# A change to a kernel

A Trainium2 kernel in raw Bass. Each change is traced through the code before it is run; then its result is given, and at the end why.

## The inputs

From the reference program:

~~~python
kernel_name = 'mk_dlrm_tower_d1_rec_r8_01dc1e'
~~~

The reference program's inputs, by name, type and shape:

~~~text
dense_ctx: float32 [1024, 16]
ids: int32 [1024, 32]
tbl_0: float32 [125000, 16]
tbl_1: float32 [1250, 16]
tbl_2: float32 [1000, 16]
tbl_3: float32 [125000, 16]
tbl_4: float32 [125000, 16]
tbl_5: float32 [1250, 16]
tbl_6: float32 [12500, 16]
tbl_7: float32 [1250, 16]
tbl_8: float32 [1000, 16]
tbl_9: float32 [1000, 16]
tbl_10: float32 [1250, 16]
tbl_11: float32 [125000, 16]
tbl_12: float32 [1250, 16]
tbl_13: float32 [12500, 16]
tbl_14: float32 [1250, 16]
tbl_15: float32 [1250, 16]
tbl_16: float32 [1000, 16]
tbl_17: float32 [1000, 16]
tbl_18: float32 [12500, 16]
tbl_19: float32 [125000, 16]
tbl_20: float32 [125000, 16]
tbl_21: float32 [1250, 16]
tbl_22: float32 [125000, 16]
tbl_23: float32 [125000, 16]
tbl_24: float32 [12500, 16]
tbl_25: float32 [125000, 16]
tbl_26: float32 [125000, 16]
tbl_27: float32 [125000, 16]
tbl_28: float32 [12500, 16]
tbl_29: float32 [125000, 16]
tbl_30: float32 [12500, 16]
tbl_31: float32 [1000, 16]
W_top1: float32 [272, 512]
b_top1: float32 [512]
W_top2: float32 [512, 256]
b_top2: float32 [256]
W_top3: float32 [256, 1]
L0_rec_W0: float32 [128, 1024]
L0_rec_b0: float32 [128]
L0_rec_W1: float32 [128, 2048]
L0_rec_b1: float32 [128]
L0_rec_W2: float32 [128, 2048]
L0_rec_b2: float32 [128]
~~~

## The kernel

This version passes the check below. Parts that the changes do not touch are left out, as marked.

~~~python
from contextlib import ExitStack
import concourse.bass as bass
from concourse import mybir
ALU = mybir.AluOpType
AXIS = mybir.AxisListType
ACT = mybir.ActivationFunctionType
F32 = mybir.dt.float32
F32R = mybir.dt.float32r
I32 = mybir.dt.int32
U32 = mybir.dt.uint32
P = 128
FIELDS = 32
EMBED = 16
HALF = 64
QUAD = 4
COLS = QUAD * P
TILES_PER_BLOCK = EMBED // QUAD
ITEM = 2
GROUP = 4
CHUNKS = FIELDS * HALF // P
GROUPS = CHUNKS // GROUP
ITEMS = CHUNKS // ITEM
XROWS = FIELDS + FIELDS // 2
# ... lines 24 to 29 left out
TOP1, TOP2 = 512, 256
def number(t):
    return TILES_PER_BLOCK * t[0] + t[1]
# ... lines 33 to 36 left out
TAIL = (0, -1)
SLOT = [(1, 0), (1, 1), (2, 0), (1, 2), (2, 1), (1, 3), (0, 0), (2, 2), TAIL, (1, 4), (0, 1),
        (2, 3), (1, 5), (2, 4), (1, 6), (2, 5), (1, 7), (2, 6), (2, 7)]
EARLY = {-1: [TAIL, (0, 0), (0, 1)],
         0: [(1, 0), (1, 1), (0, 0), (1, 2), TAIL, (1, 3), (0, 1), (1, 4), (1, 5), (1, 6), (1, 7)]}
TURN_AFTER = {-1: (0, 1), 0: (1, 4)}
START = 2
WHOLE, BY_POOL, BY_DVE = range(3)
SPLIT = (BY_POOL, BY_DVE)
# ... lines 46 to 54 left out
def kind_of(item, last):
    if item[0] < 2 or item == WHOLE2:
        return WHOLE
    return BY_DVE if last and item in LAST_BY_DVE else BY_POOL
# ... lines 59 to 66 left out
def of_kind(items, kind, last=False):
    return [x for x in items if x != TAIL and kind_of(x, last) == kind]
class Plan:
    def __init__(self, tiles):
        self.tiles = tiles
        self.steady = [len(of_kind(SLOT, kind)) for kind in (WHOLE, *SPLIT)]
        assert all(TILES_PER_BLOCK * n % ring == 0 for n, ring in zip(self.steady, RING))
    def items(self, s):
        return slot_items(number(s), self.tiles) if isinstance(s[0], int) else SLOT
    def is_last(self, s):
        return isinstance(s[0], int) and number(s) == self.tiles
    def kind(self, s, item):
        return kind_of(item, self.is_last(s))
    def before(self, kind, n):
        return sum(len(of_kind(slot_items(m, self.tiles), kind)) for m in range(-1, n))
    def rank(self, s, item):
        return of_kind(self.items(s), self.kind(s, item), self.is_last(s)).index(item)
    def entry(self, s, item):
        kind = self.kind(s, item)
        if isinstance(s[0], int):
            return self.before(kind, number(s)) + self.rank(s, item)
        return TILES_PER_BLOCK * self.steady[kind] * s[0] + self.before(kind, s[1]) + self.rank(s, item)
    def place(self, s, item, ring):
        kind = self.kind(s, item)
        if isinstance(s[0], int):
            return self.entry(s, item) % ring[kind]
        return (self.before(kind, s[1]) + self.rank(s, item)) % ring[kind]
def dlrm_tower(nc, dense_ctx, ids, tables, w_top1, b_top1, w_top2, b_top2, w_top3,
# ... lines 95 to 97 left out
    TILES = BLOCKS * TILES_PER_BLOCK
    assert len(tables) == FIELDS
    plan = Plan(TILES)
    LAST0, LAST1, LAST2 = (0, GROUP // ITEM - 1), (1, ITEMS - 1), (2, ITEMS - 1)
    with ExitStack() as ctx:
        def sb(name, shape, dt=F32):
            return ctx.enter_context(nc.sbuf_tensor(name, shape, dt))
        def sb_at(name, shape, dt=F32):
            size = BYTES
            for n in shape[1:]:
                size *= n
            tensor = sb(name, shape, dt)
            return tensor, nc.sbuf_base - size
        def over(name, shape, dt, address):
            return nc.alloc_sbuf_tensor_at(name, shape, dt, offset=address)
        def ps(name, shape):
            return ctx.enter_context(nc.psum_tensor(name, shape, F32))
        def sem(name):
            return ctx.enter_context(nc.semaphore(name))
# ... lines 117 to 124 left out
        wt_dense_parts = sb("wt_dense_parts", [P, TOP1], F32R)
        ident = sb("ident", [P, P])
        bias0 = sb("bias0", [P, 1])
        bias1 = sb("bias1", [P, 1])
        bias_kept = sb("bias_kept", [P, 1])
        bias_last = sb("bias_last", [P, 1])
        neg_last = sb("neg_last", [P, 1])
        last_tiles = sb("last_tiles", [P, 1])
        bt1 = sb("bt1", [P, TOP1 // P])
        bt2 = sb("bt2", [P, TOP2 // P])
        ids_sb = sb("ids_sb", [P, BLOCKS, FIELDS], I32)
        ids_now = sb("ids_now", [P, FIELDS], I32)
        emb, emb_at = sb_at("emb", [P, FIELDS, EMBED])
        looked_up = sb("looked_up", [P, FIELDS, EMBED])
# ... lines 139 to 145 stand in the diff
        tail_high, tail_high_at = sb_at("tail_high", [P, COLS], F32R)
        tail_parts, tail_parts_at = sb_at("tail_parts", [P, COLS], F32R)
        high = [None] + [[sb(f"high{kind}{r}", [P, ITEM, COLS], F32R) for r in range(RING[kind])]
                         for kind in SPLIT]
        unsplit, low = [None], [None]
        for kind in SPLIT:
            unsplit.append([])
            low.append([])
            for r in range(RING[kind]):
                raw, raw_at = sb_at(f"unsplit{kind}{r}", [P, ITEM, COLS])
                unsplit[kind].append(raw)
                low[kind].append(over(f"low{kind}{r}", [P, ITEM, COLS], F32R, raw_at))
        kept = [sb(f"kept{p}", [P, COLS]) for p in range(KEPT)]
        acc_kept = sb("acc_kept", [P, COLS])
        acc_last = sb("acc_last", [P, COLS])
        z_kept, z_kept_at = sb_at("z_kept", [P, batch])
# ... lines 162 to 168 stand in the diff
        wt1_high = over("wt1_high", WT, F32R, shifted_at + 2 * TOP1 * BYTES)
        wt2 = over("wt2", WT, F32, emb_at)
        wt2_low = over("wt2_low", WT, F32R, emb_at)
        wt2_high = over("wt2_high", WT, F32R, four_times_at)
        hidden1 = over("hidden1", [P, 2 * TOP1 // P, TOP1], F32, spread_at[0])
        hidden1_low = over("hidden1_low", [P, 2 * TOP1 // P, TOP1], F32R, spread_at[0])
        hidden1_high = over("hidden1_high", [P, 2 * TOP1 // P, TOP1], F32R, spread_at[0] + 2 * TOP1 // P * TOP1 * BYTES)
        y0 = ps("y0", [P, COLS])
        y1 = ps("y1", [P, COLS])
        y2 = [ps(f"y2_{p}", [P, COLS]) for p in range(2)]
        h0 = [ps(f"h0_{p}", [P, COLS]) for p in range(2)]
        h1 = ps("h1", [P, COLS])
        xT = ps("xT", [P, COLS])
        prep = [bank[:, :].rearrange("p (a b) -> p a b", b=P) for bank in y2]
        s_ids = sem("s_ids")
        s_w0 = sem("s_w0")
        s_w1 = sem("s_w1")
        s_w2 = sem("s_w2")
        s_ordered = sem("s_ordered")
        s_dense = sem("s_dense")
        s_biases = sem("s_biases")
        s_wt1 = sem("s_wt1")
# ... lines 191 to 197 stand in the diff
        s_turned = sem("s_turned")
        s_stored = sem("s_stored")
        s_w_high = sem("s_w_high")
        s_tail_w = sem("s_tail_w")
        s_clear = sem("s_clear")
        s_denseT = sem("s_denseT")
        s_dense_high = sem("s_dense_high")
        s_dense_parts = sem("s_dense_parts")
        s_now = sem("s_now")
        s_block = sem("s_block")
        s_looked = sem("s_looked")
        s_emb = sem("s_emb")
        s_four = sem("s_four")
        s_xT = sem("s_xT")
        s_xrows = sem("s_xrows")
        s_xcols = sem("s_xcols")
        s_unwrapped = sem("s_unwrapped")
        s_rotated = sem("s_rotated")
# ... lines 216 to 228 stand in the diff
        s_h0 = sem("s_h0")
        s_h1 = sem("s_h1")
        s_kept0 = sem("s_kept0")
        s_kept1 = sem("s_kept1")
        s_sum_kept = sem("s_sum_kept")
        s_sum2 = sem("s_sum2")
        s_z = sem("s_z")
        s_top_high = sem("s_top_high")
        s_top_low = sem("s_top_low")
        s_hidden_low = sem("s_hidden_low")
        s_top = sem("s_top")
        s_relu = sem("s_relu")
        s_row = sem("s_row")
        s_out = sem("s_out")
        flat = lambda ap: ap.rearrange("p a b -> p (a b)")
        w1_raw = flat(spread[0][:, 0:6, :])
        w2_raw = flat(spread[0][:, 6:12, :])
        w0_raw = flat(spread[0][:, 12:14, :])
        w0_wide = flat(spread[1][:, 9:13, :])
        w0_dist = flat(spread[0][:, 14:16, :])
        w_turned = [flat(prod[r][:, :, :]) for r in range(4)]
        dense_wide = flat(spread[1][:, 0:2, :]).rearrange("p (n c) -> p n c", c=P)
# ... lines 251 to 259 stand in the diff
                     (2, 0, 0): xT, (2, 0, 1): y0, (2, 1, 0): xT, (2, 1, 1): y0,
                     (3, 0, 0): y2[0], (3, 1, 0): y2[1]}
        PREP_GROUPS = 2 + 2 * GROUPS
        block = ctx.enter_context(nc.Block())
        @block.sync
        def _(sp):
            sp.dma_start(ids_sb[:, :, :], ids.rearrange("(n p) f -> p n f", p=P)).then_inc(s_ids, 16)
            sp.dma_start(w0_raw, w0[:, :]).then_inc(s_w0, 16)
            ALL, MORE = FIELDS * HALF, (CHUNKS + WRAP - FIELDS) * HALF
            for to, of in ((slice(0, ALL), slice(0, ALL)), (slice(ALL, ALL + MORE), slice(0, MORE))):
                sp.dma_start(w1_raw[0:HALF, to], w1[HALF:P, of]).then_inc(s_w1, 16)
                sp.dma_start(w1_raw[HALF:P, to], w1[0:HALF, of]).then_inc(s_w1, 16)
            for to, of in ((slice(0, ALL), slice(0, ALL)), (slice(ALL, ALL + MORE), slice(0, MORE))):
                sp.dma_start(w2_raw[:, to], w2[:, of]).then_inc(s_w2, 16)
            for to, of in ((bias0[HALF:P, :], b0[HALF:P]), (bias1[0:HALF, :], b1[HALF:P]),
                           (bias_kept[0:HALF, :], b0[0:HALF]), (bias_kept[HALF:P, :], b1[0:HALF]),
                           (bias_last[:, :], b2)):
                sp.dma_start(to, of.rearrange("(p a) -> p a", a=1)).then_inc(s_biases, 16)
            def store_x(t):
                sp.wait_ge(s_xrows, number(t) + 1)
                sp.dma_start(xcols[number(t)], xrows[:, :]).then_inc(s_xcols, 16)
            def load_shifted(t):
                x = xcols[number(t)]
# ... lines 283 to 294 stand in the diff
                if not (isinstance(t[0], int) and number(t) < 2):
                    item = (2, GROUP // ITEM * (g + 1) - 1)
                    sp.wait_ge(s_made[plan.kind(after(t, -1), item)], plan.entry(after(t, -1), item) + 1)
                sp.dma_start(spread[k % 2][:, GROUP * g:GROUP * (g + 1), :],
                             bass.AP(x.tensor, x.offset + GROUP * g * COLS,
                                     [[2 * COLS, P // RUN], [0, RUN], [1, GROUP * COLS]])
                             ).then_inc(s_spread[k % 2][g], 16)
            def load_factors(t):
                store_x(t)
                load_shifted(t)
                load_spread(after(t, -1), GROUPS - 1)
                for g in range(GROUPS - 1):
                    load_spread(t, g)
            sp.wait_ge(s_clear, 2)
            for a in range(P // COPY):
                lanes = slice(COPY * a, COPY * a + DENSE)
                sp.dma_start(dense_wide[:, :, lanes], dense_ctx.rearrange("(n p) c -> p n c", p=P)).then_inc(s_dense, 16)
                sp.dma_start(wt_dense[lanes, :], w_top1[2 * P:2 * P + DENSE, :]).then_inc(s_dense, 16)
            sp.dma_start(wt3[:, :], w_top3.rearrange("(c p) n -> p (c n)", p=P), allow_slow_non_contiguous=True).then_inc(s_top_b, 16)
            sp.dma_start(bt1[:, :], b_top1.rearrange("(c p) -> p c", p=P), allow_slow_non_contiguous=True).then_inc(s_top_b, 16)
            sp.dma_start(bt2[:, :], b_top2.rearrange("(c p) -> p c", p=P), allow_slow_non_contiguous=True).then_inc(s_top_b, 16)
            sp.wait_ge(s_stored, PREP_GROUPS)
            store_x((0, 0))
            sp.wait_ge(s_xcols, 16)
# ... lines 319 to 322 left out
            sp.wait_ge(s_dense_parts, 1)
            sp.wait_ge(s_first, 2 * len(FIRST_ORDER))
            sp.wait_ge(s_xcols, 16 * 2)
# ... lines 326 to 333 left out
            with sp.Fori(0, BLOCKS - 1) as i:
# ... lines 335 to 338 left out
            sp.wait_ge(s_made[WHOLE], plan.entry((BLOCKS - 1, TILES_PER_BLOCK - 2), LAST0) + 1)
            sp.dma_start(wt1[:, :].rearrange("p (c n) -> p c n", n=TOP1),
                         w_top1[0:2 * P, :].rearrange("(c p) n -> p c n", p=P)).then_inc(s_wt1, 16)
            sp.wait_ge(s_four, TILES)
            sp.dma_start(wt2[:, :].rearrange("p (c n) -> p c n", n=TOP2),
                         w_top2.rearrange("(c p) n -> p c n", p=P)).then_inc(s_wt2, 16)
            for n in range(2):
                sp.wait_ge(s_row, n + 1)
                sp.dma_start(out.rearrange("b a -> a b")[:, TOP1 * n:TOP1 * (n + 1)],
                             y_rows[n][0:1, :]).then_inc(s_out, 16)
            sp.wait_ge(s_out, 32)
        @block.gpsimd
        def _(pool):
            pool.memset(ident[:, :], 0.0).then_inc(s_ones, 1)
# ... lines 353 to 359 stand in the diff
                pool.wait_ge(s_now, b + 1)
                pool.sem_inc(s_block, 1)
            def begin(b):
                pool.wait_ge(s_looked, 16 * FIELDS * b)
                pool.wait_ge(s_emb, b)
                next_ids(b)
            def look_up(f):
                pool.indirect_dma_start(
                    out=looked_up[:, f, :], out_offset=None, in_=tables[f][:, :],
                    in_offset=bass.IndirectOffsetOnAxis(ap=ids_now[:, f:f + 1].bitcast(U32), axis=0),
                ).then_inc(s_looked, 16)
            def split_low(s, item):
                e, kind = plan.entry(s, item), BY_POOL
                pool.wait_ge(s_high[kind], e + 1)
                r = plan.place(s, item, RING)
                pool.tensor_tensor(low[kind][r][:, :, :], unsplit[kind][r][:, :, :],
                                   high[kind][r][:, :, :].bitcast(F32), ALU.subtract).then_inc(s_low[kind], 1)
# ... lines 377 to 383 stand in the diff
                b = s[0] + (s[1] + 2) // TILES_PER_BLOCK + 1
                left = list(range(FIELDS // TILES_PER_BLOCK)) if not isinstance(b, int) or b < BLOCKS else []
                items = plan.items(s)
                mine = of_kind(items, BY_POOL, plan.is_last(s))
                def look_up_some(count):
                    for _ in range(count):
                        if left:
                            look_up(FIELDS // TILES_PER_BLOCK * quarter + left.pop(0))
                look_up_some(LOOKUPS_FIRST[quarter > 0])
                for n, item in enumerate(mine):
                    split_low(s, item)
                    if TAIL in items and item == (2, 2):
# ... lines 396 to 421 left out
        def _(pe):
# ... lines 423 to 428 left out
            def turn_dense():
                pe.wait_ge(s_dense, 16 * 2 * P // COPY)
                for b in range(BLOCKS):
                    last = pe.transpose((y0, y1)[b // GROUP][:, P * (b % GROUP):P * (b % GROUP + 1)], dense_wide[:, b, :],
# ... lines 433 to 435 left out
            pe.wait_ge(s_sym, 10)
            turn(0, GROUP, P, lambda c: w0_dist[:, P * c:P * (c + 1)])
            turn(1, 1, P, lambda c: w0_dist[:, P * GROUP:P * (GROUP + 1)])
            for g in range(2 * GROUPS):
                if g == GROUPS:
                    turn_dense()
                pe.wait_ge(s_ordered, g // 2 + 1)
                if g >= GROUPS:
                    for _ in range(IDLE_TURNS):
                        pe.transpose(xT[:, 0:P], ident[:, :], ident[:, :])
                turn(2 + g, GROUP, P, lambda c: w_turned[g // 2][:, P * (GROUP * (g % 2) + c):P * (GROUP * (g % 2) + c + 1)])
            pe.wait_ge(s_stored, PREP_GROUPS)
            with pe.Fori(0, IDLE_LOOPS):
                for _ in range(IDLE_TURNS):
                    pe.transpose(xT[:, 0:P], ident[:, :], ident[:, :])
            def turn_x(t):
                pe.wait_ge(s_four, number(t) + 1)
# ... lines 453 to 458 stand in the diff
                last.then_inc(s_xT, 1)
            def accumulator(s, layer):
                return y2[(s[1] - 1) % 2] if layer == 2 else (y0, y1)[layer]
            def begin_layer(s, layer):
                if layer == 0:
                    pe.wait_ge(s_kept0, number(s) + 1)
                elif layer == 1:
                    pe.wait_ge(s_kept1, number(s))
                elif not isinstance(s[0], int) or number(s) >= 2:
                    pe.wait_ge(s_sum2, number(s) - 2 + 1)
            def multiply(s, item):
# ... lines 470 to 473 left out
                e, kind = plan.entry(s, item), plan.kind(s, item)
                if kind == WHOLE:
                    z = prod[plan.place(s, item, RING)]
# ... lines 477 to 479 left out
                        last = pe.matmul(y[:, :], w, z[:, c, :], start=(n == 0 and c == 0),
                                         stop=(item in (LAST0, LAST1) and c == ITEM - 1))
                    last.then_inc(s_used[kind], 1)
                else:
                    z = high[kind][plan.place(s, item, RING)]
                    pe.wait_ge(s_high[kind], e + 1)
                    for c in range(ITEM):
                        for w in (w2T_high, w2T_low):
                            pe.matmul(y[:, :], w[:, ITEM * n + c, :], z[:, c, :],
                                      start=(n == 0 and c == 0 and w is w2T_high), stop=False)
            def multiply_low(s, item):
# ... lines 491 to 496 stand in the diff
                z = low[kind][plan.place(s, item, RING)]
                pe.wait_ge(s_low[kind], plan.entry(s, item) + 1)
                for c in range(ITEM):
                    last = pe.matmul(accumulator(s, layer)[:, :], w2T_high[:, ITEM * n + c, :],
                                     z[:, c, :], start=False, stop=(item == LAST2 and c == ITEM - 1))
                last.then_inc(s_used[kind], 1)
            def slot(s, between={}):
                items = plan.items(s)
                nxt = after(s, 2)
                turn_after = (2, 4) if (2, 4) in items else TURN_AFTER.get(number(s))
                waiting = None
                for item in items:
                    if item != TAIL:
# ... lines 510 to 512 left out
                    waiting = item if item == TAIL or plan.kind(s, item) != WHOLE else None
                    if item in between:
                        first_unit(between[item])
                    if item == turn_after and (not isinstance(s[0], int) or number(nxt) < TILES):
# ... lines 517 to 519 left out
                        turn_x(nxt)
                if waiting:
                    multiply_low(s, waiting)
            turn_x((0, 0))
            pe.wait_ge(s_dense_parts, 1)
            def turn_rotated(t, n, c):
                pe.wait_ge(s_rotated, len(FIRST_ORDER) * t + n + 1)
                for e in range(QUAD):
                    last = pe.transpose(first_shifted[t][c][:, P * e:P * (e + 1)], rotated[t][c][:, P * e:P * (e + 1)],
                                        ident[:, :])
                last.then_inc(s_first, 1)
            for n, c in enumerate(FIRST_ORDER):
# ... lines 532 to 538 stand in the diff
            with pe.Fori(0, BLOCKS - 1) as i:
                for k in range(START, START + TILES_PER_BLOCK):
                    slot((i, k))
            def three_passes(y, w_high, w_low, z_high, z_low, start=False, stop=False):
                pe.matmul(y, w_high, z_high, start=start, stop=False)
                pe.matmul(y, w_low, z_high, start=False, stop=False)
                return pe.matmul(y, w_high, z_low, start=False, stop=stop)
            def top1(unit, col):
                _, n, m = unit
                rows = slice(TOP1 * n, TOP1 * (n + 1))
                cols = slice(TOP1 * col + P * m, TOP1 * col + P * (m + 1))
                return three_passes(unit_bank[unit][:, :], wt1_high[:, cols], wt1_low[:, cols],
                                    z_high[n][col][:, :], z_low[col][:, rows], stop=(col == 1))
            def top1_dense(unit):
                _, n, m = unit
                pe.matmul(unit_bank[unit][:, :], wt_dense_parts[:, P * m:P * (m + 1)],
                          dense_parts[:, TOP1 * n:TOP1 * (n + 1)], start=True, stop=False)
            def top2(unit):
                _, n, m = unit
                pe.wait_ge(s_hidden_low, TOP1 // P * (n + 1))
# ... lines 559 to 561 left out
                for c in range(TOP1 // P):
                    cols = slice(TOP2 * c + P * m, TOP2 * c + P * (m + 1))
                    of = TOP1 // P * n + c
                    last = three_passes(unit_bank[unit][:, :], wt2_high[:, cols], wt2_low[:, cols],
                                        hidden1_high[:, of, :], hidden1_low[:, of, :],
                                        start=(c == 0), stop=(c == TOP1 // P - 1))
                last.then_inc(s_top, 1)
            def top3(unit):
                _, n, _ = unit
# ... lines 571 to 588 left out
            pe.wait_ge(s_made[plan.kind((BLOCKS - 1, TILES_PER_BLOCK), LAST2)],
                       plan.entry((BLOCKS - 1, TILES_PER_BLOCK), LAST2) + 1)
# ... lines 591 to 607 left out
        @block.scalar
        def _(act):
            TOP_HIGH_AFTER = {(TILES - 1, (2, 2)): (0, 1), (TILES - 1, (2, 3)): (2,), (TILES - 1, (2, 4)): (3,),
                              (TILES, (2, 4)): (4,)}
            RELU_AFTER = {(TILES, (2, 3)): (1, 0, 0), (TILES, (2, 5)): (1, 0, 1), (TILES, (2, 7)): (1, 0, 2)}
            for r, (raw, s_w, landed) in enumerate(((w1_raw, s_w1, 64), (w1_raw, s_w1, 64), (w2_raw, s_w2, 32), (w2_raw, s_w2, 32))):
                act.wait_ge(s_w, landed)
                for half in range(2):
                    first = (2 * GROUP * (r % 2) + CHUNKS * half) * HALF
                    last = act.copy(w_turned[r].rearrange("p (c h i j) -> p h c i j", h=2, i=HALF // RUN, j=RUN)[:, half],
                                    bass.AP(raw.tensor, raw.offset + first,
# ... lines 619 to 625 stand in the diff
            act.wait_ge(s_dense, 16 * 2 * P // COPY)
            act.copy(wt_dense_parts[:, :], wt_dense).then_inc(s_dense_high, 1)
            def take_rows(t):
                b = t[0] + t[1] // TILES_PER_BLOCK
                act.wait_ge(s_looked, 16 * FIELDS * (b + 1))
                act.copy(emb[:, :, :], looked_up[:, :, :]).then_inc(s_emb, 1)
            def repeat_fields(t):
                q = t[1] % TILES_PER_BLOCK
                act.wait_ge(s_emb, t[0] + t[1] // TILES_PER_BLOCK + 1)
                act.wait_ge(s_xT, number(t))
                act.copy(four_times[:, :, :, :],
                         emb[:, :, QUAD * q:QUAD * (q + 1)].rearrange("p f e -> p e f").unsqueeze(2).to_broadcast(
                             [P, QUAD, GROUP, FIELDS])).then_inc(s_four, 1)
            def take_x(t):
                act.wait_ge(s_xT, number(t) + 1)
                act.wait_ge(s_xcols, 16 * number(t))
                act.copy(xrows[:, :], xT[0:XROWS, :]).then_inc(s_xrows, 1)
            def go_on(h, y, half, bias, s_h):
                lanes = slice(half * HALF, half * HALF + HALF)
                for to in (slice(0, HALF), slice(HALF, P)):
                    last = act.activation(h[to, :], y[lanes, :], ACT.Relu, bias=bias[lanes, :])
                last.then_inc(s_h, 1)
            def keep(t, y, half, s_kept):
                lanes = slice(half * HALF, half * HALF + HALF)
                act.activation(kept[t[1] % KEPT][lanes, :], y[lanes, :], ACT.Relu,
                               bias=bias_kept[lanes, :]).then_inc(s_kept, 1)
            def split_high(s, item):
                e, kind = plan.entry(s, item), plan.kind(s, item)
                act.wait_ge(s_made[kind], e + 1)
                r = plan.place(s, item, RING)
                act.copy(high[kind][r][:, :, :], unsplit[kind][r][:, :, :]).then_inc(s_high[kind], 1)
            def next_h0(s):
                act.wait_ge(s_used[WHOLE], plan.entry(s, LAST0) + 1)
                go_on(h0[(s[1] + 1) % 2], y0, 1, bias0, s_h0)
                if not isinstance(s[0], int) or number(s) >= 2:
                    act.wait_ge(s_sum_kept, number(s) - 1)
                keep(after(s, 1), y0, 0, s_kept0)
            def slot(s):
                items = plan.items(s)
                nxt = after(s, 2)
                more = not isinstance(s[0], int) or number(nxt) < TILES
                ready_after = (2, 2) if (2, 2) in items else (0, 0)
                h0_after = (2, 4) if (2, 4) in items else None
# ... lines 669 to 678 stand in the diff
                        for part in TOP_HIGH_AFTER[number(s), item]:
                            top_high(part)
                    if isinstance(s[0], int) and (number(s), item) in RELU_AFTER:
                        if item == (2, 3):
                            act.wait_ge(s_top_b, 3 * 16)
                        relu(RELU_AFTER[number(s), item])
                    if more and item == x_after:
                        take_x(nxt)
                    if item == h0_after and LAST0 in items:
                        next_h0(s)
                    if more and item == ready_after:
                        if nxt[1] % TILES_PER_BLOCK == 0:
# ... lines 691 to 696 left out
                if LAST1 in items:
                    act.wait_ge(s_used[WHOLE], plan.entry(s, LAST1) + 1)
                    if LAST2 in items:
                        act.wait_ge(s_made[plan.kind(s, LAST2)], plan.entry(s, LAST2) + 1)
                    go_on(h1, y1, 0, bias1, s_h1)
                    keep(s, y1, 1, s_kept1)
            def top_high(part):
                n, col = part // 4, part % 4 % 2
                if part in (0, 1, 4):
                    act.wait_ge(s_tail_used, TILES)
                if part in (0, 1):
                    copy = act.copy(z_high[0][col][:, :], (z_kept, z_last)[col][:, 0:TOP1])
                elif part == 2:
                    act.wait_ge(s_wt1, 16)
                    copy = act.copy(wt1_high[:, :], wt1[:, :])
                elif part == 3:
                    act.wait_ge(s_wt2, 16)
                    act.wait_ge(s_xT, TILES)
                    act.wait_ge(s_xcols, 16 * TILES)
                    copy = act.copy(wt2_high[:, :], wt2[:, :])
                else:
                    act.wait_ge(s_z, 2 * BLOCKS + col)
                    copy = act.copy(z_high[1][col][:, :], (z_kept, z_last)[col][:, TOP1:2 * TOP1])
                copy.then_inc(s_top_high, 1)
            def relu(unit):
                layer, n, m = unit
                act.wait_ge(s_top, units_to(unit))
                bank = unit_bank[unit][:, :]
                if layer == 1:
                    of = TOP1 // P * n + m
                    act.activation(hidden1[:, of, :], bank, ACT.Relu, bias=bt1[:, m:m + 1])
                    act.activation(hidden1_high[:, of, :], bank, ACT.Relu, bias=bt1[:, m:m + 1]).then_inc(s_relu, 1)
                else:
                    act.activation(prod[2 * n + m][:, 0, :], bank, ACT.Relu, bias=bt2[:, m:m + 1]).then_inc(s_relu, 1)
            take_rows((0, 0))
            repeat_fields((0, 0))
            take_x((0, 0))
# ... lines 734 to 744 stand in the diff
                slot((0, k))
            with act.Fori(0, BLOCKS - 1) as i:
                for k in range(START, START + TILES_PER_BLOCK):
                    slot((i, k))
            for k in range(START, TILES_PER_BLOCK + 1):
                slot((BLOCKS - 1, k))
            relu((1, 0, 3))
            top_high(5)
            for unit in UNITS[UNITS.index((1, 0, 3)) + 1:]:
                if unit[0] < 3:
                    relu(unit)
        @block.vector
        def _(dve):
            dve.memset(dense_wide, 0.0).then_inc(s_clear, 1)
            dve.memset(wt_dense, 0.0).then_inc(s_clear, 1)
            wide = w0_wide.rearrange("p (f g) -> p f g", g=2 * FIELDS)
            raw = w0_raw.rearrange("p (f g) -> p f g", g=FIELDS)
            dve.wait_ge(s_w0, 16)
            for n in range(2):
                dve.tensor_tensor(wide[:, :, FIELDS * n:FIELDS * (n + 1)], raw, raw.rearrange("p f g -> p g f"),
                                  ALU.add).then_inc(s_sym, 1)
            dve.wait_ge(s_sym, 2)
# ... lines 767 to 781 stand in the diff
            dve.tensor_copy(w0_dist[:, FIELDS * (H + 1):FIELDS * (H + GROUP)].rearrange("p (a f) -> p a f", f=FIELDS),
                            once.unsqueeze(1).to_broadcast([P, GROUP - 1, FIELDS])).then_inc(s_sym, 1)
            homes = [w0T[:, :, :], w0T_tail[:, :]]
            homes += [w1T[:, GROUP * g:GROUP * (g + 1), :] for g in range(GROUPS)]
            homes += [w2T_high[:, GROUP * g:GROUP * (g + 1), :] for g in range(GROUPS)]
            lows = {2 + GROUPS + g: w2T_low[:, GROUP * g:GROUP * (g + 1), :] for g in range(GROUPS)}
            def dense_low():
                dve.wait_ge(s_dense_high, 1)
                for lanes in (slice(COPY, 2 * COPY), slice(3 * COPY, P)):
                    for n, bank in enumerate((y0, y1)):
                        rows = slice(TOP1 * n, TOP1 * (n + 1))
                        dve.tensor_tensor(dense_parts[lanes, rows], bank[lanes, :], dense_parts[lanes, rows].bitcast(F32),
                                          ALU.subtract)
                dve.tensor_tensor(wt_dense_parts[HALF:P, :], wt_dense[HALF:P, :], wt_dense_parts[HALF:P, :].bitcast(F32),
                                  ALU.subtract).then_inc(s_dense_parts, 1)
            for n, home in enumerate(homes):
# ... lines 798 to 809 left out
                elif n in lows:
# ... lines 811 to 819 left out
            dve.tensor_scalar(neg_last[:, :], bias_last[:, :], -1.0, None, ALU.mult).then_inc(s_neg, 1)
            dve.tensor_scalar(last_tiles[:, :], bias_last[:, :], float(TILES_PER_BLOCK), None, ALU.mult).then_inc(s_neg, 1)
            dve.wait_ge(s_neg, 2)
            dve.wait_ge(s_stored, PREP_GROUPS)
            dve.sem_inc(s_sum2, 1)
            dve.sem_inc(s_z, 1)
            def rotate(t):
                unwrapped_rows = unwrapped[t].rearrange("p (e w) -> p e w", w=XROWS)
                for to, fields in ((slice(0, FIELDS), FIELDS), (slice(FIELDS, XROWS), XROWS - FIELDS)):
                    dve.tensor_copy(unwrapped_rows[:, :, to], emb[:, 0:fields, QUAD * t:QUAD * (t + 1)].rearrange(
                        "p f e -> p e f")).then_inc(s_unwrapped, 1)
# ... lines 831 to 854 stand in the diff
                    if n == 0:
                        dve.wait_ge(s_h0, number(t) + 1)
                    if n % (GROUP // ITEM) == 0:
                        dve.wait_ge(s_spread[t[1] % 2][n // (GROUP // ITEM)], 16 * uses_of_parity(t))
                if item == (2, 0):
                    dve.wait_ge(s_h1, number(t) + 1)
                e, kind = plan.entry(s, item), plan.kind(s, item)
                if not isinstance(e, int) or e >= RING[kind]:
                    dve.wait_ge(s_used[kind], e - RING[kind] + 1)
                r = plan.place(s, item, RING)
                z = prod[r][:, :, :] if kind == WHOLE else unsplit[kind][r][:, :, :]
                dve.tensor_tensor(z, x[:, ITEM * n:ITEM * (n + 1), :],
                                  b[:, :].unsqueeze(1).to_broadcast([P, ITEM, COLS]), ALU.mult).then_inc(s_made[kind], 1)
            def split_low(s, item):
                e, kind = plan.entry(s, item), BY_DVE
                dve.wait_ge(s_high[kind], e + 1)
                r = plan.place(s, item, RING)
                dve.tensor_tensor(low[kind][r][:, :, :], unsplit[kind][r][:, :, :],
                                  high[kind][r][:, :, :].bitcast(F32), ALU.subtract).then_inc(s_low[kind], 1)
            def first_of_block(t, col):
# ... lines 875 to 877 left out
                if not isinstance(b, int) or b > 0:
# ... lines 879 to 889 left out
            def add_last(t):
                dve.wait_ge(s_used[plan.kind(after(t, 1), LAST2)], plan.entry(after(t, 1), LAST2) + 1)
                y = y2[t[1] % 2]
# ... lines 893 to 899 left out
            def fold(acc, z, t):
                b = t[0] + t[1] // TILES_PER_BLOCK
                dve.tensor_reduce(z[:, bass.ds(P * b, P)], acc[:, :].rearrange("p (e b) -> p b e", b=P),
# ... lines 903 to 914 left out
            def top_low(part):
# ... lines 916 to 920 left out
                else:
                    rows = slice(TOP1 * n, TOP1 * (n + 1))
                    dve.tensor_tensor(z_low[col][:, rows], (z_kept, z_last)[col][:, rows],
                                      z_high[n][col][:, :].bitcast(F32), ALU.subtract).then_inc(s_top_low, 1)
            def hidden_low(unit):
                _, n, m = unit
                dve.wait_ge(s_relu, units_to(unit, (1, 2)))
                of = TOP1 // P * n + m
                dve.tensor_tensor(hidden1_low[:, of, :], hidden1[:, of, :], hidden1_high[:, of, :].bitcast(F32),
                                  ALU.subtract).then_inc(s_hidden_low, 1)
            def slot(s):
# ... lines 932 to 938 stand in the diff
                    waiting = item if mine else None
                    if s[1] >= START and item == ADD_KEPT_AFTER:
                        add_kept(after(s, -2))
                    if s[1] >= START and item == FOLD_KEPT_AFTER:
                        fold_kept(after(s, -2))
                    if plan.is_last(s) and item == (2, 0):
                        add_kept(after(s, -2))
                    if plan.is_last(s) and item == (2, 3):
                        add_kept(after(s, -1))
                        fold_kept(after(s, -1))
                    if item == (2, 3) and s[1] >= START:
                        add_last(after(s, -2))
                    if isinstance(s[0], int) and (number(s), item) in TOP_LOW_AFTER:
                        for part in TOP_LOW_AFTER[number(s), item]:
                            top_low(part)
                    if isinstance(s[0], int) and (number(s), item) in HIDDEN_AFTER:
# ... lines 955 to 974 left out
            for m in range(TOP1 // P):
# ... lines 976 to 980 left out
def kernel(**inputs):
# ... lines 982 to 993 left out
    xcols = nc.dram_tensor("xcols", (tiles, XROWS, COLS), F32, kind="Internal").ap()
# ... lines 995 to 1000 left out
~~~

## The check

Each version is built for the chip and then run in the instruction-level simulator with its race detector on. The run must end, and the outputs must be finite and agree with the reference within bounds. A version can fail by a data race, a semaphore race, a deadlock, NaN or inf, wrong values, a read of memory that it has not written, or a refusal by the build. The simulator fills memory that was never written with NaN and refuses most reads of bytes that still belong to an earlier tile. The race detector takes semaphore waits and drains, with what follows from them, as order. Queue order serves between TensorE's matmuls and transposes, except in the row-tile case below; on another engine it does not order a compute instruction's write after an earlier compute instruction's read, whatever the distance. It also counts as data races, when nothing orders them, two engines on one PSUM bank and 32-partition quadrant, reads included; two matmuls from different row tiles of one tiling mode into one bank and quadrant; and two Pool instructions in which different Q7 cores both read or both write the same 16 partitions, the cores being counted from each operand's start partition. A wait on an engine's compute instruction covers its earlier compute instructions. Most reads of SBUF or PSUM bytes last written under another tensor's name are refused, padding included.

## Change 1, to the kernel above

~~~diff
--- before.py
+++ after.py
@@ -139,7 +139,7 @@
         four_times, four_times_at = sb_at("four_times", [P, QUAD, GROUP, FIELDS])
         xrows = sb("xrows", [XROWS, COLS])
         shifted, shifted_at = sb_at("shifted", [P, GROUP, COLS])
-        shifted_tail, shifted_tail_at = sb_at("shifted_tail", [P, COLS])
+        _, spare_at = sb_at("spare", [P, COLS])
         spread, spread_at = zip(*[sb_at(f"spread{p}", [P, CHUNKS, COLS]) for p in range(2)])
         prod = [sb(f"prod{r}", [P, ITEM, COLS]) for r in range(RING[WHOLE])]
         tail, tail_at = sb_at("tail", [P, COLS])
@@ -162,7 +162,7 @@
         z_last, z_last_at = sb_at("z_last", [P, batch])
         z_low = [over("z_kept_low", [P, batch], F32R, z_kept_at), over("z_last_low", [P, batch], F32R, z_last_at)]
         z_high = [[over("z_high00", [P, TOP1], F32R, tail_at), over("z_high01", [P, TOP1], F32R, tail_high_at)],
-                  [over("z_high10", [P, TOP1], F32R, tail_parts_at), over("z_high11", [P, TOP1], F32R, shifted_tail_at)]]
+                  [over("z_high10", [P, TOP1], F32R, tail_parts_at), over("z_high11", [P, TOP1], F32R, spare_at)]]
         WT = [P, 2 * TOP1]
         wt1 = over("wt1", WT, F32, shifted_at)
         wt1_low = over("wt1_low", WT, F32R, shifted_at)
@@ -191,7 +191,6 @@
         s_wt2 = sem("s_wt2")
         s_top_b = sem("s_top_b")
         s_ones = sem("s_ones")
-        s_zero = sem("s_zero")
         s_ident = sem("s_ident")
         s_neg = sem("s_neg")
         s_sym = sem("s_sym")
@@ -216,13 +215,12 @@
         s_first = sem("s_first")
         s_first_rows = sem("s_first_rows")
         s_shifted = sem("s_shifted")
-        s_shifted_tail = sem("s_shifted_tail")
         s_spread = [[sem(f"s_spread{p}{g}") for g in range(GROUPS)] for p in range(2)]
         s_made = [sem(f"s_made{kind}") for kind in (WHOLE, *SPLIT)]
         s_high = [None] + [sem(f"s_high{kind}") for kind in SPLIT]
         s_low = [None] + [sem(f"s_low{kind}") for kind in SPLIT]
         s_used = [sem(f"s_used{kind}") for kind in (WHOLE, *SPLIT)]
-        s_tail = sem("s_tail")
+        s_tail_square = sem("s_tail_square")
         s_tail_high = sem("s_tail_high")
         s_tail_low = sem("s_tail_low")
         s_tail_used = sem("s_tail_used")
@@ -251,9 +249,9 @@
         wt_dense = spread[1][:, 2, :]
         FIRST_AT = (3, 9)
         unwrapped = [flat(spread[1][:, n:n + 1, :])[:, 0:QUAD * XROWS] for n in FIRST_AT]
-        rotated = [[spread[1][:, n + 1 + c, :] for c in range(GROUP + 1)] for n in FIRST_AT]
-        first_shifted = [[y1, y2[0], y2[1], h1, h0[1]], [y2[1], h1, h0[1], y2[0], y2[0]]]
-        FIRST_ORDER = [GROUP, 0, 1, 2, 3]
+        rotated = [[spread[1][:, n + 1 + c, :] for c in range(GROUP)] for n in FIRST_AT]
+        first_shifted = [[y1, y2[0], y2[1], h1], [y2[1], h1, h0[1], y2[0]]]
+        FIRST_ORDER = [0, 1, 2, 3]
         y_rows = [acc_kept, acc_last]
         unit_bank = {(1, 0, 0): y0, (1, 0, 1): y1, (1, 0, 2): h0[0], (1, 0, 3): h0[1],
                      (1, 1, 0): y1, (1, 1, 1): h0[0], (1, 1, 2): h0[1], (1, 1, 3): h1,
@@ -283,12 +281,9 @@
                 sp.wait_ge(s_xcols, 16 * (number(t) + 1))
                 for j in range(GROUP):
                     sp.dma_start(shifted[FIELDS * j:FIELDS * (j + 1), :, :],
-                                 bass.AP(x.tensor, x.offset + GROUP * j * COLS,
+                                 bass.AP(x.tensor, x.offset + (GROUP * j + 1) * COLS,
                                          [[COLS, FIELDS], [1, GROUP * COLS]])
                                  ).then_inc(s_shifted, 16)
-                for j in range(GROUP):
-                    sp.dma_start(shifted_tail[FIELDS * j:FIELDS * (j + 1), :],
-                                 x[FIELDS // 2:XROWS, :]).then_inc(s_shifted_tail, 16)
             def load_spread(t, g):
                 x = xcols[number(t)]
                 k = t[1]
@@ -353,7 +348,6 @@
             pool.wait_ge(s_ones, 1)
             pool.affine_select(out=ident[:, :], in_=ident[:, :], compare_op=ALU.not_equal, fill=1.0,
                                base=0, pattern=[[-1, P]], channel_multiplier=1).then_inc(s_ident, 1)
-            pool.memset(tail_high[:, :].bitcast(F32), 0.0).then_inc(s_zero, 1)
             pool.wait_ge(s_ids, 16)
             def next_ids(b):
                 pool.tensor_copy(ids_now[:, :], ids_sb[:, bass.ds(b, 1), :]).then_inc(s_now, 1)
@@ -377,7 +371,7 @@
             def split_tail(s):
                 pool.wait_ge(s_tail_high, number(s) + 2)
                 pool.wait_ge(s_tail_used, number(s) + 1)
-                pool.tensor_tensor(tail_parts[:, :], tail[:, :], tail_high[:, :].bitcast(F32),
+                pool.tensor_tensor(tail_parts[HALF:P, :], tail[HALF:P, :], tail_high[HALF:P, :].bitcast(F32),
                                    ALU.subtract).then_inc(s_tail_low, 1)
             def slot(s):
                 quarter = (s[1] + 2) % TILES_PER_BLOCK
@@ -453,6 +447,7 @@
                 if not (isinstance(t[0], int) and number(t) == 0):
                     pe.wait_ge(s_xrows, number(t))
                     pe.wait_ge(s_made[WHOLE], plan.entry(after(t, -2), LAST0) + 1)
+                    pe.wait_ge(s_tail_square, number(t))
                 for e in range(QUAD):
                     last = pe.transpose(xT[:, P * e:P * (e + 1)],
                                         four_times[:, e, :, :].rearrange("p a f -> p (a f)"), ident[:, :])
@@ -491,6 +486,7 @@
                 layer, n = item
                 if item == TAIL:
                     pe.wait_ge(s_tail_low, number(s) + 2)
+                    pe.wait_ge(s_tail_square, number(s) + 2)
                     pe.matmul(y0[:, :], w0T_tail[:, :], tail_parts[:, :], start=False, stop=False).then_inc(s_tail_used, 1)
                     return
                 kind = plan.kind(s, item)
@@ -532,7 +528,7 @@
                 turn_rotated(0, n, c)
             slot((0, -1))
             for n, c in enumerate(FIRST_ORDER):
-                pe.wait_ge(s_first_rows, len(FIRST_ORDER) + (1 if c == 3 else 0))
+                pe.wait_ge(s_first_rows, len(FIRST_ORDER))
                 turn_rotated(1, n, c)
             for k in range(START):
                 slot((0, k))
@@ -619,7 +615,6 @@
                                             [list(raw.ap[0]), [HALF, 2 * GROUP], [2 * HALF + RUN, HALF // RUN], [1, RUN]]))
                 last.then_inc(s_ordered, 1)
             act.wait_ge(s_biases, 5 * 16)
-            act.wait_ge(s_zero, 1)
             act.wait_ge(s_denseT, 1)
             for n, bank in enumerate((y0, y1)):
                 act.copy(dense_parts[:, TOP1 * n:TOP1 * (n + 1)], bank[:, :])
@@ -669,10 +664,12 @@
                 x_after = (2, 5) if (2, 5) in items else None
                 for item in items:
                     if item == TAIL:
-                        act.wait_ge(s_tail, number(s) + 2)
+                        act.wait_ge(s_xT, number(s) + 2)
                         act.wait_ge(s_tail_low, number(s) + 1)
-                        act.copy(tail[0:HALF, :].bitcast(F32R), tail[0:HALF, :])
-                        act.copy(tail_high[HALF:P, :], tail[HALF:P, :]).then_inc(s_tail_high, 1)
+                        act.activation(tail_high[HALF:P, :], xT[HALF:P, :], ACT.Square)
+                        act.activation(tail[HALF:P, :], xT[HALF:P, :], ACT.Square).then_inc(s_tail_high, 1)
+                        act.wait_ge(s_tail_used, number(s) + 1)
+                        act.activation(tail_parts[0:HALF, :], xT[0:HALF, :], ACT.Square).then_inc(s_tail_square, 1)
                     elif plan.kind(s, item) != WHOLE:
                         split_high(s, item)
                     if isinstance(s[0], int) and (number(s), item) in TOP_HIGH_AFTER:
@@ -734,11 +731,10 @@
             def take_first(t):
                 for n, c in enumerate(FIRST_ORDER):
                     act.wait_ge(s_first, len(FIRST_ORDER) * t + n + 1)
-                    act.copy(shifted_tail[:, :] if c == GROUP else shifted[:, c, :], first_shifted[t][c][:, :]).then_inc(
+                    act.copy(shifted[:, c, :], first_shifted[t][c][:, :]).then_inc(
                         s_first_rows, 1)
             take_first(0)
             slot((0, -1))
-            act.wait_ge(s_tail, 1)
             act.wait_ge(s_made[WHOLE], GROUP // ITEM)
             take_first(1)
             for k in range(START):
@@ -767,15 +763,16 @@
             def diagonal(ap, width, start, count):
                 return bass.AP(ap.tensor, ap.offset + start, [list(ap.ap[0]), [width + 1, count]])
             H = FIELDS // 2
-            for a in range(GROUP):
+            for a in reversed(range(GROUP)):
                 dve.tensor_copy(w0_dist[:, P * a:P * (a + 1)].rearrange("p (j f) -> p j f", f=FIELDS),
-                                bass.AP(w0_wide.tensor, w0_wide.offset + a,
+                                bass.AP(w0_wide.tensor, w0_wide.offset + a + 1,
                                         [list(w0_wide.ap[0]), [GROUP, GROUP], [2 * FIELDS + 1, FIELDS]])).then_inc(s_sym, 1)
             dve.wait_ge(s_sym, 3)
-            dve.tensor_copy(w0_dist[:, 0:FIELDS], diagonal(w0_raw, FIELDS, 0, FIELDS)).then_inc(s_sym, 1)
-            dve.tensor_copy(w0_dist[:, FIELDS * H:FIELDS * H + H],
+            dve.tensor_copy(w0_dist[:, FIELDS * H:FIELDS * (H + 1)],
+                            diagonal(w0_raw, FIELDS, 0, FIELDS)).then_inc(s_sym, 1)
+            dve.tensor_copy(w0_dist[:, FIELDS * (H - 1):FIELDS * (H - 1) + H],
                             diagonal(w0_raw, FIELDS, H, H)).then_inc(s_sym, 1)
-            dve.tensor_copy(w0_dist[:, FIELDS * H + H:FIELDS * (H + 1)],
+            dve.tensor_copy(w0_dist[:, FIELDS * (H - 1) + H:FIELDS * H],
                             diagonal(w0_raw, FIELDS, H * FIELDS, H)).then_inc(s_sym, 1)
             dve.wait_ge(s_sym, 9)
             once = w0_dist[:, FIELDS * H:FIELDS * (H + 1)]
@@ -831,24 +828,17 @@
                 dve.wait_ge(s_unwrapped, 2 * (t + 1))
                 for c in FIRST_ORDER:
                     dve.tensor_copy(rotated[t][c].rearrange("p (e a f) -> p e a f", a=GROUP, f=FIELDS),
-                                    bass.AP(unwrapped[t].tensor, unwrapped[t].offset + (c if c < GROUP else FIELDS // 2),
-                                            [list(unwrapped[t].ap[0]), [XROWS, QUAD],
-                                             [GROUP if c < GROUP else 0, GROUP], [1, FIELDS]])).then_inc(s_rotated, 1)
+                                    bass.AP(unwrapped[t].tensor, unwrapped[t].offset + c + 1,
+                                            [list(unwrapped[t].ap[0]), [XROWS, QUAD], [GROUP, GROUP], [1, FIELDS]])).then_inc(s_rotated, 1)
             def multiply(s, item):
                 layer, n = item
                 t = after(s, {0: 1, 1: 0, 2: -1}[layer])
                 if isinstance(s[0], int) and number(s) < 1 and layer == 0:
-                    dve.wait_ge(s_first_rows, len(FIRST_ORDER) * number(t) + {TAIL: 1, (0, 0): 3, (0, 1): 5}[item])
+                    dve.wait_ge(s_first_rows, len(FIRST_ORDER) * number(t) + {(0, 0): 2, (0, 1): 4}[item])
                 elif item == (0, 0):
                     dve.wait_ge(s_shifted, 16 * GROUP * (number(t) - 1))
                 if item == (0, 0):
                     dve.wait_ge(s_xT, number(t) + 1)
-                if item == TAIL:
-                    if not isinstance(t[0], int) or number(t) > 1:
-                        dve.wait_ge(s_shifted_tail, 16 * GROUP * (number(t) - 1))
-                    dve.wait_ge(s_tail_low, number(t))
-                    dve.tensor_tensor(tail[:, :], shifted_tail[:, :], xT[:, :], ALU.mult).then_inc(s_tail, 1)
-                    return
                 x = shifted if layer == 0 else spread[t[1] % 2]
                 b = (xT, h0[t[1] % 2], h1)[layer]
                 if layer == 1:
@@ -932,7 +922,9 @@
                 waiting = None
                 items = plan.items(s)
                 for item in items:
-                    mine = item != TAIL and plan.kind(s, item) == BY_DVE
+                    if item == TAIL:
+                        continue
+                    mine = plan.kind(s, item) == BY_DVE
                     multiply(s, item)
                     if waiting:
                         split_low(s, waiting)
~~~

### Trace

1. Hunks, in order.
- `shifted_tail` becomes an unnamed `spare`; `z_high11` overlays `spare_at`.
- `s_zero`, `s_shifted_tail` and `s_tail` go; `s_tail_square` is new.
- `rotated`, `first_shifted` and `FIRST_ORDER` shrink from 5 entries to 4.
- `load_shifted` starts one row later; the `shifted_tail` DMAs go.
- Pool: the memset of `tail_high` goes; `split_tail` covers `HALF:P` only.
- PE: `turn_x` and the TAIL matmul wait on `s_tail_square`; the `s_first_rows` wait for tile 1 is 4 throughout.
- ScalarE: the `s_zero` wait goes; TAIL becomes three `Square` activations out of PSUM `xT`; `take_first` writes `shifted` only; `act.wait_ge(s_tail, 1)` goes.
- VectorE: `w0_dist` copies are reversed, shifted by one and re-placed; `rotate` offsets become `c + 1`; `s_first_rows` counts change; the TAIL product goes and TAIL is skipped.

2. New ScalarE reads of bank `xT`, against PE. TAIL of slot s reads tile s+1 after `act.wait_ge(s_xT, number(s) + 2)`; `turn_x` of tile s+1 brings `s_xT` to s+2. The overwrite is `turn_x` of tile s+2, which waits `s_tail_square >= s+2`. The third `Square` of slot s makes that count: slot -1 gives 1, slot 0 gives 2. A wait on it covers the two earlier activations. PE is ordered on both sides.

3. The same reads against VectorE. `multiply` takes `b = (xT, h0[...], h1)[layer]`, so items (0,0) and (0,1) of slot s read all 128 partitions of `xT`, tile s+1. The Trainium skill, "PSUM — Partial Sum Buffer", states that two engines on one bank and quadrant collide even when both only read; the check counts it as a race. Is ScalarE's TAIL ordered against these two VectorE reads?

4. Slot -1, `EARLY[-1] = [TAIL, (0, 0), (0, 1)]`. ScalarE runs `take_first(0)`, whose four copies bring `s_first_rows` to 4, then `slot((0, -1))`. Its TAIL waits are `s_xT >= 1`, met since `turn_x((0, 0))`, `s_tail_low >= 0` and `s_tail_used >= 0`. None depends on a VectorE multiply, so the squares do not follow the VectorE reads.

5. The other direction. VectorE skips TAIL. For (0,0), t is tile 0: it waits `s_first_rows >= 2` and `s_xT >= 1`; for (0,1), `s_first_rows >= 4`. Increments 2 and 4 come from copies that precede the squares on ScalarE, so they cover `take_x((0, 0))` but not the squares. The ring wait is skipped if the entry is below `RING[WHOLE]`: entries are 0 and 1, and `w_turned` indexes `prod[r]` for `range(4)`, so the ring holds at least 4. Neither `s_tail_high` nor `s_tail_square` is waited on in the printed VectorE `multiply` or `slot`. The VectorE lines 955 to 974 that call these slots are left out. On the printed lines, after the fourth copy ScalarE reads `xT[HALF:P]` (quadrants 2, 3) and `xT[0:HALF]` (quadrants 0, 1) while VectorE (0,1) reads all four quadrants, with no order either way. Before the change, the TAIL reader of `xT` was VectorE itself.

6. Steady slot. Order is (0,0), (2,2), TAIL, (1,4), (0,1). ScalarE's `split_high` of (2,2) waits `s_made`, covering (0,0). For (0,1), VectorE waits only `s_used[WHOLE]` of an entry a ring earlier. Whether that passes PE's TAIL matmul depends on `RING` and lines 510 to 512, left out. This is later than step 5 in any case.

7. `w0_dist` rewrite. Loop order a = 3, 2, 1, 0, raising `s_sym` to 3, 4, 5, 6. Copy a writes columns 128a to 128a+127. `dve.wait_ge(s_sym, 3)` now covers a = 3, columns 384 to 511. The fix-ups write 512 to 543, 480 to 495 and 496 to 511; the last two overwrite copy a = 3, and the wait closes that. Reads of `w0_wide` reach offset a+1 + 12 + 65·31 = 2031 at a = 3, under the 2048 of one 32×64 block. Counts stay 2+4+3 = 9, then 10 for PE's `s_sym` wait. `once` is columns 512 to 543, written before the wait for 9.

8. Values. Chunk c, group j holds distance 4j+c+1: 1 to 16. `shifted` reads rows 4j+1+f+c of `xcols`, at most 13+31+3 = 47, inside `XROWS` = 48. `rotate` reads c+1+4j+f, at most 47 within each 48-wide row. Distance 16 sits at a = 3, j = 3, columns 480 to 511, filled from unsymmetrised `w0_raw`. Distance 0 moves to the tail as squares. The indices agree; the tail weight split in lines 798 to 809 is left out.

9. Tail buffers. Pool reads `tail[HALF:P]` and `tail_high[HALF:P]` after `s_tail_high >= s+2`, raised by the second activation, covering the first. ScalarE rewrites them after `s_tail_low >= s+1`, Pool's previous subtract. `tail_parts[0:HALF]` is written after `s_tail_used >= s+1` and read by PE after `s_tail_square >= s+2`. All 128 partitions of `tail_parts` have a writer. `tail_high[0:HALF]` is no longer read, so the memset and `s_zero` are unneeded. ScalarE may read PSUM; its float32r outputs match the dtype its `copy` already writes into `high`.

10. Removed waits and new counts. `act.wait_ge(s_tail, 1)` guarded `shifted_tail`; `shifted` remains guarded by `s_made[WHOLE] >= 2`. For tile 1 VectorE waits 4+2 = 6 and 4+4 = 8, matching `take_first(1)`. PE's tile 1 banks y2[1], h1, y2[0] are read by `take_first(0)`, closed by `s_first_rows >= 4`. SP's `s_first >= 2 * len(FIRST_ORDER)` is 8, matching eight turns. `z_high11` is written by `top_high(5)` after `s_z`, then read under its own name; nothing else touches `spare`. SBUF use is unchanged.

11. Deadlock. In slot -1, PE's `turn_x` of tile 1 needs `s_tail_square >= 1`, which needs only `s_xT >= 1`. In slot 0, `turn_x` of tile 2 follows (1,4) and needs the squares of slot 0, which need `s_tail_used >= 1` from PE's slot -1. In steady slots it follows (2,4), later than TAIL. No cycle appears.

12. Weighing. The build, counts, bounds and values hold on the printed lines. The unordered ScalarE and VectorE reads of bank `xT` in slot -1 are missing order on every schedule and come before any output. The forecast is a data race, a PSUM bank conflict between the `Square` activations and the layer-0 `tensor_tensor`.

Verdict before the run: it fails with a data race (chance of passing: 10 in 100).

### Result

The version failed with a data race.

~~~text
PsumBankConflict: PSUM bank conflict (core 0): Activation READ(xT) and the earlier DVE READ(xT) both use PSUM bank 7, partitions 64-95, and nothing orders them: the earlier instruction is DVE instruction #43 and engine Activation is only synchronized with DVE instructions through #42.
Prior Instruction I-2844 : DVE TensorTensor wait:S[s_xT]>=1 out=[dt.float32@prod0_set:[[1024, 128], [1, 1024]]] in=[dt.float32@shifted_set:[[2048, 128], [1, 1024]], dt.float32@xT_set:[[512, 128], [0, 2], [1, 512]]] op=AluOpType.mult  update:S[s_made0]++1
Current Instruction I-2323 : ACT Activation wait:S[s_tail_low]>=0 out=[dt.float32r@tail_high_set+32768:[[512, 64], [1, 512]]] in=[dt.float32@xT_set+32768:[[512, 64], [1, 512]], 0, 1, 0] func=ActivationFunctionType.Square 
~~~

## Trying a fix

Steps 4 and 5 found this: ScalarE's first `Square` (`xT`, partitions 64-95, bank 7) is unordered against VectorE's slot -1 read. Instruction #43, writing `prod0`, is item (0,0); step 5 highlighted (0,1). ScalarE must wait for both through `LAST0`, which also covers later slots.

~~~diff
--- before.py
+++ after.py
@@ -666,4 +666,5 @@
                     if item == TAIL:
                         act.wait_ge(s_xT, number(s) + 2)
+                        act.wait_ge(s_made[WHOLE], plan.entry(s, LAST0) + 1)
                         act.wait_ge(s_tail_low, number(s) + 1)
                         act.activation(tail_high[HALF:P, :], xT[HALF:P, :], ACT.Square)
~~~

The wait puts every square after both layer-0 reads of its slot; the next tile's reads follow `s_xT`, which follows `s_tail_square`. In slot -1 it needs a count of 2, which VectorE reaches unaided. The risk is deadlock in later slots: (1,4) and (0,1) must be made before TAIL, which a ring of at least four allows. Left-out VectorE waits or the left-out lines that place the tail matmul could still expose a second fault. Chance of passing: 82 in 100.

The patched version failed with a data race.

~~~text
RaceCondition: Serialization hazard (Pool instruction with Q7 core 4 reading SBUF partitions 64-79 then Pool instruction with Q7 core 0 reading SBUF partitions 64-79): the earlier instruction completes at semaphore $124 >= 576 and engine Pool has only waited for $124 >= 512 when the current instruction issues; two Q7 cores both reading, or both writing, the same 16 SBUF partitions at the same time can corrupt data and hang the Pool engine (seen on trn2 hardware). Make the Pool engine wait for the earlier instruction's completion before it issues the current one.
Earlier instruction:
[cut]
~~~

### A second try, on top of the first

The first fault is gone; another that it hid now shows. `split_tail` starts all operands at partition 64 (`HALF`), so its Q7 core 0 reads 64-79; core 4 reads them in an instruction starting at 0. The message is cut, but $124 is likely `s_looked`: 512 is 16·32, awaited by `begin(1)`, and 576 is 16·36, the fourth `look_up` of block 1. The change's `HALF:P` brought this, and `split_low` would clash likewise. Waits would be needed before and after `split_tail`, so starting it at partition 0 is better. A full-width subtract needs both lower halves defined: zero in `tail_high`, and the rounded square in `tail`, so that `tail_parts` receives it unchanged. Pool must await that third square, on `s_tail_square`. No other printed Pool operand starts past 0.

~~~diff
--- before.py
+++ after.py
@@ -192,4 +192,5 @@
         s_top_b = sem("s_top_b")
         s_ones = sem("s_ones")
+        s_zero = sem("s_zero")
         s_ident = sem("s_ident")
         s_neg = sem("s_neg")
@@ -349,4 +350,6 @@
             pool.affine_select(out=ident[:, :], in_=ident[:, :], compare_op=ALU.not_equal, fill=1.0,
                                base=0, pattern=[[-1, P]], channel_multiplier=1).then_inc(s_ident, 1)
+            pool.memset(tail_high[0:HALF, :].bitcast(F32), 0.0).then_inc(s_zero, 1)
+            pool.wait_ge(s_zero, 1)
             pool.wait_ge(s_ids, 16)
             def next_ids(b):
@@ -371,6 +374,7 @@
             def split_tail(s):
                 pool.wait_ge(s_tail_high, number(s) + 2)
+                pool.wait_ge(s_tail_square, number(s) + 2)
                 pool.wait_ge(s_tail_used, number(s) + 1)
-                pool.tensor_tensor(tail_parts[HALF:P, :], tail[HALF:P, :], tail_high[HALF:P, :].bitcast(F32),
+                pool.tensor_tensor(tail_parts[:, :], tail[:, :], tail_high[:, :].bitcast(F32),
                                    ALU.subtract).then_inc(s_tail_low, 1)
             def slot(s):
@@ -670,6 +674,5 @@
                         act.activation(tail_high[HALF:P, :], xT[HALF:P, :], ACT.Square)
                         act.activation(tail[HALF:P, :], xT[HALF:P, :], ACT.Square).then_inc(s_tail_high, 1)
-                        act.wait_ge(s_tail_used, number(s) + 1)
-                        act.activation(tail_parts[0:HALF, :], xT[0:HALF, :], ACT.Square).then_inc(s_tail_square, 1)
+                        act.activation(tail[0:HALF, :].bitcast(F32R), xT[0:HALF, :], ACT.Square).then_inc(s_tail_square, 1)
                     elif plan.kind(s, item) != WHOLE:
                         split_high(s, item)
~~~

All printed Pool operands then start at partition 0, so each 16 partitions keep one Q7 core. Pool waits for its memset and all three squares; `s_tail_low` guards the rewrite of `tail`, and `s_tail_used` that of `tail_parts`. The third square waits on nothing further, so it adds no cycle. The restored semaphore fits the former count and no space is added. What remains is the first patch's later-slot wait, the left-out lines that place the tail matmul, and the left-out tail weights. Chance of passing: 84 in 100.

The patched version passed the check.

The pass confirms the two patches together; the patched version was not run on a chip. Both faults are cured. The wait on `LAST0` gives up the overlap of the squares with item (0,1). The change's half-width subtract, its removal of the memset and the direct write of `tail_parts[0:HALF]` are given up too. "(1,4) and (0,1) must be made before TAIL" is false of slot 0, where they are (1,3) and (0,1). "Which VectorE reaches unaided" is too strong: for (0,1) VectorE waits `s_first_rows >= 4`, so it needs the four copies of `take_first(0)`. ScalarE issues them before the new wait, so no cycle follows. Naming $124 and `begin(1)` was a guess, resting on left-out lines.

## Why change 1 failed

The first rule is in the Trainium skill, "PSUM — Partial Sum Buffer": two engines may not use one bank and quadrant at once, even both reading. Before the change, the TAIL product `dve.tensor_tensor(tail[:, :], shifted_tail[:, :], xT[:, :], ALU.mult)` ran on the same engine as the layer-0 reads of `xT`, so no pair of engines met there. Overlapping reads on a chip raise `PSUM_COLLISION` and mostly return wrong data (not run).

The second fault showed once the first was gone. The check counts the Q7 cores from each operand's start partition, and two different cores may not both read, or both write, the same 16 partitions without a wait for completion or an explicit drain between them. Before the change, `split_tail` took `[:, :]` like `split_low`, so the same core served the same partitions in both. The message adds that such a pair can corrupt data and hang the Pool engine, as seen on trn2 hardware.

The trace in hindsight. Steps 3 to 5 decided the forecast, by the real cause of the first failure. Step 5 illustrated the conflict with (0,1); the message names (0,0), which step 4 covers.

Step 9 checked who writes and reads each half, but not which Q7 core serves partitions 64 to 127 in a subtract that starts at `HALF`. That was the second fault, which the first one hid, so step 12 weighed one fault where there were two.

Step 11 is false in "needs only `s_xT >= 1`": those squares also stand behind `take_first(0)`, which waits `s_first >= 4`. PE issues those turns before slot -1, so no cycle follows.

Step 6's doubt about steady (0,1) stays open for the failing version; in the patched version the squares wait for `LAST0` in every slot with a TAIL. The patched version keeps the rewrites of steps 7, 8 and 10, and it passed with them, though none was run alone. Step 9's `tail_parts` scheme was replaced, not run to the end.

To carry over. When a read of a PSUM tensor moves to another engine, list every other engine's access to that bank and quadrant, reads included, and find a semaphore path in one direction for each pair. Start with the first slot, where waits such as `s_tail_low >= 0` order nothing. When a Pool instruction is narrowed to a later start partition, recount which Q7 core serves each 16 partitions, and compare it with the Pool instructions before and after.
